# A change to a kernel

A Trainium2 kernel in raw Bass. Each change is traced through the code before it is run; then its result is given, and at the end why.

## The kernel

This version passes the check below. Parts that the changes do not touch are left out, as marked.

~~~python
from contextlib import ExitStack
import concourse.bass as bass
from concourse import mybir
ALU = mybir.AluOpType
ACT = mybir.ActivationFunctionType
# ... lines 6 to 11 stand in the diff
TOPK = 6
NGRP = 8
TOPG = 4
CAP = 64
# ... lines 16 to 28 stand in the diff
    assert 2 * CAP == P
    CH = 512
    NC = T // CH
# ... lines 32 to 42 stand in the diff
        def sb(name, shape, dt=F32):
            return ctx.enter_context(nc.sbuf_tensor(name, shape, dt))
# ... lines 45 to 70 stand in the diff
        st = sb("st", [P, NT, 6])
        mv = sb("mv", [P, NT, 2])
        rstd = sb("rstd", [P, NT])
# ... lines 74 to 82 stand in the diff
            o += n
            return cst[:, o - n:o]
        ident = cut(P)
        lower = cut(NGRP * NGRP)
        ones = cut(L)
        parity = cut(2)
# ... lines 89 to 97 stand in the diff
            at += n
            return SCR[:, at - n:at]
        sco = take(NT * E).rearrange("p (t e) -> p t e", e=E)
        scb = take(NT * E).rearrange("p (t e) -> p t e", e=E)
        msk = take(NT * (E + 2)).rearrange("p (t e) -> p t e", e=E + 2)
# ... lines 103 to 106 left out
        keyA = take(HT)
# ... lines 108 to 111 left out
        wsum = take(NT)
        wrec = take(NT)
# ... lines 114 to 120 stand in the diff
        gT = take(KD * CH).rearrange("p (k t) -> p k t", k=KD)
        ug = take(KD * CH).rearrange("p (k t) -> p k t", k=KD)
# ... lines 123 to 129 stand in the diff
        psR = [ctx.enter_context(nc.psum_tensor(f"psR{b}", [P, 512], F32)) for b in range(2)]
        YR = 2 * T + 2 * P
        table = nc.dram_tensor("table", [T, XGW], F32)
# ... lines 133 to 138 stand in the diff
        A_full = [sem(f"A_full{b}") for b in range(2)]
        A_free = [sem(f"A_free{b}") for b in range(2)]
        C_full = [sem(f"C_full{b}") for b in range(2)]
        C_free = [sem(f"C_free{b}") for b in range(2)]
        dve_step = sem("dve_step")
# ... lines 144 to 146 left out
        xn_ready = sem("xn_ready")
        xt_ready = sem("xt_ready")
        xn_stored = sem("xn_stored")
# ... lines 150 to 159 left out
        idx_ready = sem("idx_ready")
        hid_ready = sem("hid_ready")
# ... lines 162 to 184 stand in the diff
        NPAIR = NT // 2
        T_ln = [0, NPAIR + NP, 2 * NPAIR + NP]
        T_ex = [NPAIR, 3 * NPAIR + NP]
        UP = NC * HB
        NA = 3 + 2 * KD * 2 - 2 + 0
        ATT_A = 1 + 3 * KD
        A_up = [0, UP + NP + NC * ATT_A]
        A_ex = [UP, 2 * UP + NP + NC * ATT_A]
        A_att = UP + NP
        C_dn = [0, NPAIR + NP + NPAIR]
        C_ex = [NPAIR, 3 * NPAIR + NP]
# ... lines 196 to 202 stand in the diff
        plane_t = [pl[0:2 * T, :].rearrange("(t p c) d -> p t (c d)", p=P, c=2) for pl in planes]
# ... lines 204 to 245 stand in the diff
                        pass
                    for c in range(CHAINS):
                        sp.dma_start(PL[:, b, :, 2 * c:2 * c + 2, :],
# ... lines 249 to 293 stand in the diff
                for i in range(NP):
# ... lines 295 to 343 stand in the diff
                    n = C_dn[f] + c * TC // 2 + q
                    if n >= 2:
                        pe.wait_ge(C_free[n % 2], n // 2)
                    for j in range(2):
                        tt = (2 * q + j) * P
                        for h in range(HB):
                            mm = pe.matmul(psC[n % 2][:, j * D:(j + 1) * D], HID[:, c % 2, h, tt:tt + P], sd[:, h, :],
                                           start=(h == 0), stop=(h == HB - 1))
                    mm.then_inc(C_full[n % 2], 1)
            def mask_T(f):
# ... lines 354 to 357 left out
                mm.then_inc(maskT_ready, 1)
            def key_slots(f):
                pe.wait_ge(slots_ready, f + 1)
                for h in range(2):
                    mm = pe.matmul(psR[1][h * CAP:(h + 1) * CAP, 0:NP], lstB[0:E, 0:CAP], sel[0:E, h * NP:(h + 1) * NP],
                                   start=True, stop=True)
# ... lines 364 to 387 stand in the diff
                w = (n * 2) // EW
                pe.wait_ge(h_ready, n + 1)
                u = C_ex[f] + i
                pe.wait_ge(C_free[u % 2], u // 2)
                for s in range(2):
                    e = (2 * i + s) % EW
# ... lines 394 to 401 stand in the diff
                mask_T(f)
                down(f, 0)
# ... lines 404 to 416 left out
            def attention(c):
                n = [A_att + c * ATT_A]
                def slot():
                    u = n[0]
# ... lines 421 to 475 stand in the diff
        def _(act):
            steps = [0]
            def link(ins):
# ... lines 479 to 491 stand in the diff
                for h in range(HB):
                    n = A_up[f] + c * HB + h
                    act.wait_ge(*full(A_full, n))
# ... lines 495 to 497 left out
                    act.nop().then_inc(A_free[n % 2], 1)
                    act.activation(HID[:, c % 2, h, :], HID[:, c % 2, h, :], ACT.Square).then_inc(hid_ready, 1)
            def shared_out(f, c):
# ... lines 501 to 511 stand in the diff
                    ins = act.activation(sco[:, h * 8:(h + 1) * 8, :],
                                         psR[h][:, :].rearrange("p (t e) -> p t e", e=E), ACT.Sigmoid)
                    ins.then_inc(scores_ready, 1)
# ... lines 515 to 522 left out
                def relu(i):
# ... lines 524 to 528 left out
                    act.activation(RH[:, n % 3, :], psA[u % 2][:, 0:P], ACT.Relu).then_inc(relu_ready, 1)
                    act.wait_ge(relu_ready, n + 1)
                    act.nop().then_inc(A_free[u % 2], 1)
                def gated(i):
                    n = f * NP + i
                    u = C_ex[f] + i
# ... lines 535 to 547 stand in the diff
                        gated(s - 1)
            def attention(c):
                n = A_att + c * ATT_A
                act.wait_ge(*full(A_full, n))
# ... lines 552 to 562 stand in the diff
                    u = n + 1 + r
                    act.wait_ge(*full(A_full, u))
                    act.activation(gT[:, r, :], psA[u % 2][:, :], ACT.Sigmoid, bias=bg2[:, r:r + 1]).then_inc(gT_ready, 1)
# ... lines 566 to 580 stand in the diff
            steps = [0]
            def link(ins):
                steps[0] += 1
                ins.then_inc(dve_step, 1)
                dve.wait_ge(dve_step, steps[0])
            def stats(ln, g):
# ... lines 587 to 589 left out
                for j in range(g * TC, (g + 1) * TC):
                    ins = dve.bn_aggr(mv[:, j, :], st[:, j, :])
                link(ins)
                s = mv[:, g * TC:(g + 1) * TC, 1]
                dve.tensor_scalar(s, s, EPS, None, ALU.add).then_inc(mean_var, 1)
# ... lines 595 to 615 stand in the diff
                NG = NT * NGRP
# ... lines 617 to 636 left out
                B = [P, NT, NGRP, NGRP]
# ... lines 638 to 657 left out
                dve.tensor_scalar(maskb[:, :, :, :].rearrange("p t h e -> p h t e"),
                                  rep[:, :, 0:E].rearrange("p (h t) e -> p h t e", h=2), FAR, None, ALU.is_equal).then_inc(mask_ready, 1)
# ... lines 660 to 665 left out
                link(dve.tensor_scalar(wrec, wrec, ROUTE_SCALE * HALF, None, ALU.mult))
# ... lines 667 to 673 stand in the diff
                    if r < CAP // 8 - 1:
                        link(dve.match_replace(b, lst[:, r * 8:(r + 1) * 8], a, 0.0))
                        a, b = b, a
                dve.nop().then_inc(list_split, 1)
# ... lines 678 to 693 left out
                dve.nop().then_inc(idx_ready, 1)
            def experts(f):
                def xd(i):
                    n = f * NP + i
                    u = T_ex[f] + i
                    dve.wait_ge(*full(T_full, u))
# ... lines 700 to 710 stand in the diff
                    dve.nop().then_inc(T_free[u % 2], 1)
                def square(i):
                    n = f * NP + i
                    dve.wait_ge(relu_ready, n + 1)
                    if n >= 3:
# ... lines 716 to 722 stand in the diff
                        square(s - 1)
            def combine(f, g):
# ... lines 725 to 732 stand in the diff
                    if c < 2 * CHAINS - 1 or f == 0:
                        link(ins)
                if f:
                    ins.then_inc(x_final, 1)
                    dve.wait_ge(x_final, g + 1)
                dve.nop().then_inc(plane_used, 1)
            def attention(c):
                n = A_att + c * ATT_A
                dve.wait_ge(gT_ready, KD * (c + 1))
                for z, (dst, b) in enumerate(((ug, bu), (vg, bv))):
                    for r in range(KD):
# ... lines 744 to 747 left out
                        dve.nop().then_inc(A_free[u % 2], 1)
                        dve.nop().then_inc(uv_used, 1)
                for r in range(KD):
                    for s in range(SEQ):
                        ins = dve.tensor_tensor_scan(cum[:, r, s * L:(s + 1) * L], ones, ug[:, r, s * L:(s + 1) * L],
                                                     0.0, ALU.mult, ALU.add)
                link(ins)
# ... lines 755 to 769 stand in the diff
                    j = c * TC + 2 * q
                    dve.wait_ge(*full(C_full, u))
                    link(dve.tensor_tensor(X[:, j:j + 2, :], X[:, j:j + 2, :],
                                           psC[u % 2][:, :].rearrange("p (t d) -> p t d", d=D), ALU.add))
                    dve.nop().then_inc(C_free[u % 2], 1)
            for g in range(NC):
                dve.wait_ge(x_loaded[g], 16)
# ... lines 777 to 799 left out
def kernel(L0_attn_x, L0_attn_Wu, L0_attn_bu, L0_attn_Wv, L0_attn_bv, L0_attn_Wg1, L0_attn_bg1, L0_attn_Wg2,
# ... lines 801 to 805 left out
    def blocks(w):
        w = np.asarray(w)
        return np.ascontiguousarray(w.reshape(-1, P, w.shape[1]).transpose(1, 0, 2))
    x = np.asarray(L0_attn_x)
    B, L, D = x.shape
    T = B * L
    w1, w2 = np.asarray(L0_ffn_w1), np.asarray(L0_ffn_w2)
    E, I, _ = w1.shape
    KD = D // P
    w1l = w1.transpose(2, 0, 1).reshape(KD, P, E, I).transpose(1, 2, 0, 3).reshape(P, E, KD * I)
    w2l = w2.transpose(2, 0, 1)
    wexp = np.ascontiguousarray(np.concatenate([w1l, w2l], axis=2))
    col = lambda v: np.asarray(v).reshape(KD, P).T
# ... lines 819 to 825 stand in the diff
    lower = (np.arange(NGRP)[None, :] < np.arange(NGRP)[:, None]).astype(np.float32)
    NP = E // 2
    sel = np.zeros((P, 2, NP), np.float32)
    for e in range(E):
        sel[e, e % 2, e // 2] = 1
# ... lines 831 to 846 stand in the diff
    out = nc.dram_tensor("out", (T, D), F32, kind="ExternalOutput").ap()
# ... lines 848 to 850 left out
~~~

## The check

Each version is built for the chip and then run in the instruction-level simulator with its race detector on. The run must end, and the outputs must be finite and agree with the reference within bounds. A version can fail by a data race, a semaphore race, a deadlock, NaN or inf, wrong values, a read of memory that it has not written, or a refusal by the build. The simulator fills memory that was never written with NaN and refuses most reads of bytes that still belong to an earlier tile.

## Change 1, to the kernel above

~~~diff
--- before.py
+++ after.py
@@ -6,6 +6,7 @@
 AX = mybir.AxisListType
 F32 = mybir.dt.float32
 BF16 = mybir.dt.bfloat16
+F16 = mybir.dt.float16
 U32 = mybir.dt.uint32
 P = 128
 EPS = 1e-5
@@ -16,13 +17,14 @@
 ROUTE_SCALE = 2.5
 HALF = 0.5
 FAR = 1e30
-def build(nc, x, wexp, gate, ebias, sup, sdown, wu, wv, wg1, wg2, vecs, consts, out):
+PASSES = ((0, 0), (1, 0), (0, 1))
+def build(nc, x, wexp, ebias, wsplit, sdown, wu, wg2, convb, vecs, consts, keys, out):
     T, D = x.shape
     NT = T // P
     KD = D // P
     E = wexp.shape[1]
     I = P
-    SH = sup.shape[2]
+    SH = sdown.shape[1] * P
     HB = SH // P
     GS = E // NGRP
     NP = E // 2
@@ -32,11 +34,13 @@
     TC = CH // P
     L = 256
     SEQ = CH // L
-    DH = wg1.shape[2]
+    DH = wg2.shape[0]
     HT = T // 2
     CHAINS = 2
     EW = 4
-    WR = 4
+    WR = 3
+    XR = 8
+    SW = L + 2
     XGW = D + E
     NLN = 3
     with ExitStack() as ctx:
@@ -45,26 +49,29 @@
         def sem(name):
             return ctx.enter_context(nc.semaphore(name))
         X = sb("X", [P, NT, D])
-        XN = sb("XN", [P, NT, D])
-        XT = sb("XT", [P, KD, T])
-        S = sb("S", [P, NT, D])
+        XF = sb("XF", [P, TC, D])
+        XN = sb("XN", [P, NT, 2, D], F16)
+        XT = sb("XT", [P, 2, KD, T // L * SW + 2], F16)
+        S = sb("S", [P, 2, 2 * D])
         HID = sb("HID", [P, 2, HB, CH])
         W = sb("W", [P, WR, EW, KD * I + D])
-        XG = sb("XG", [P, 8, XGW])
-        XD = sb("XD", [P, 3, KD, P])
+        W1 = sb("W1", [P, 3, 2, EW, KD * I], F16)
+        XG = sb("XG", [P, XR, XGW])
+        XD = sb("XD", [P, 3, 2 * KD * P], F16)
         RH = sb("RH", [P, 3, P])
         HT2 = sb("HT2", [P, 3, P])
         YO = sb("YO", [P, 4, D])
         GC = sb("GC", [P, 4])
         GJ = sb("GJ", [P, 4, 2])
-        SCR = sb("SCR", [P, 12288])
-        su = sb("su", [P, KD, SH])
+        SCR = sb("SCR", [P, 10112])
+        raw = HID[:, :, :, :].rearrange("p a b c -> p (a b c)")[:, 0:wsplit.shape[1] + 3 * KD * P]
+        w16 = sb("w16", [P, 2, raw.shape[1]], F16)
         sd = sb("sd", [P, HB, D])
-        gw = sb("gw", [P, KD, E])
         eb = sb("eb", [P, E])
         wus = sb("wus", [P, KD, D])
-        wvs = sb("wvs", [P, KD, D])
-        wg1s = sb("wg1s", [P, KD, DH])
+        cbs = sb("cbs", [1, D])
+        cb16 = sb("cb16", [1, 2, D], F16)
+        one16 = sb("one16", [1, P], F16)
         wg2s = sb("wg2s", [DH, D])
         vec = sb("vec", [P, vecs.shape[1]])
         cst = sb("cst", [P, consts.shape[1]])
@@ -74,9 +81,11 @@
         mh = sb("mh", [P, TC])
         maskb = sb("maskb", [P, NT // 2, 2, E], BF16)
         identb = sb("identb", [P, P], BF16)
+        ident16 = sb("ident16", [P, P], F16)
+        keyrow = sb("keyrow", [P, HT])
         gidx = sb("gidx", [P, NP], U32)
         sidx = sb("sidx", [P, NP], U32)
-        zero = sb("zero", [P, 512])
+        zero = sb("zero", [P, 256])
         o = 0
         def cut(n):
             nonlocal o
@@ -89,9 +98,22 @@
         half = cut(1)
         slotno = cut(1)
         sel = cut(2 * NP)
-        keyrow = cut(HT)
-        bu, bv, bg2, cb, cw0, cw1, cw2 = (vec[:, KD * i:KD * (i + 1)] for i in range(7))
-        bg1 = vec[0:DH, 7 * KD:7 * KD + 1]
+        bu, bv, bg2 = (vec[:, KD * i:KD * (i + 1)] for i in range(3))
+        cw = [vec[:, KD * i:KD * (i + 1)] for i in range(3, 6)]
+        bg1 = vec[0:DH, 6 * KD:6 * KD + 1]
+        o = 0
+        def half_of(n):
+            nonlocal o
+            o += KD * n
+            return w16[:, :, o - KD * n:o].rearrange("p h (k n) -> p h k n", k=KD)
+        gw, su, wu16, wv16, wg16 = half_of(E), half_of(SH), half_of(D), half_of(D), half_of(DH)
+        assert o == wsplit.shape[1]
+        diag = w16[:, :, o:].rearrange("p h (j k n) -> p h j k n", j=3, k=KD)
+        def tokens(half, k, t, n, shift=0):
+            b = t // L * SW + 2 + t % L + shift
+            if n <= L:
+                return XT[:, half, k, b:b + n]
+            return XT[:, half, k, b:b + n // L * SW].rearrange("p (s l) -> p s l", l=SW)[:, :, 0:L]
         at = 0
         def take(n):
             nonlocal at
@@ -114,7 +136,7 @@
         lst = take(P)
         lstA = take(P)
         lstB = take(P)
-        assert at <= 12288
+        assert at <= 10112
         PL = SCR[:, 0:2 * TC * CHAINS * 2 * D].rearrange("p (b t c d) -> p b t c d", b=2, t=TC, d=D)
         at = 0
         hA = take(CH)
@@ -123,7 +145,6 @@
         vg = take(KD * CH).rearrange("p (k t) -> p k t", k=KD)
         cum = take(KD * CH).rearrange("p (k t) -> p k t", k=KD)
         go = take(2 * KD * CH).rearrange("p (b k t) -> p b k t", b=2, k=KD)
-        cv = take(2 * KD * CH).rearrange("p (b k t) -> p b k t", b=2, k=KD)
         psT = [ctx.enter_context(nc.psum_tensor(f"psT{b}", [P, 512], F32)) for b in range(2)]
         psA = [ctx.enter_context(nc.psum_tensor(f"psA{b}", [P, 512], F32)) for b in range(2)]
         psC = [ctx.enter_context(nc.psum_tensor(f"psC{b}", [P, 512], F32)) for b in range(2)]
@@ -133,6 +154,16 @@
         planes = [nc.dram_tensor(f"plane{c}", [YR, D], F32) for c in range(CHAINS)]
         x_loaded = [sem(f"x_loaded{g}") for g in range(NC)]
         const_loaded = sem("const_loaded")
+        raw_loaded = sem("raw_loaded")
+        late_loaded = sem("late_loaded")
+        diag_made = sem("diag_made")
+        hi_made = sem("hi_made")
+        lo_made = sem("lo_made")
+        xf_ready = sem("xf_ready")
+        xhi_ready = sem("xhi_ready")
+        shared_added = sem("shared_added")
+        w_hi = sem("w_hi")
+        w_split = sem("w_split")
         w_loaded = [sem(f"w_loaded{b}") for b in range(WR)]
         T_full = [sem(f"T_full{b}") for b in range(2)]
         T_free = [sem(f"T_free{b}") for b in range(2)]
@@ -162,23 +193,19 @@
         shared_ready = sem("shared_ready")
         planes_zero = [sem(f"planes_zero{c}") for c in range(CHAINS)]
         const_made = sem("const_made")
-        gathered = [sem(f"gathered{b}") for b in range(8)]
+        gathered = [sem(f"gathered{b}") for b in range(XR)]
         xd_ready = sem("xd_ready")
         gc_ready = sem("gc_ready")
         relu_ready = sem("relu_ready")
         h_ready = sem("h_ready")
         yo_ready = sem("yo_ready")
-        mm1_done = sem("mm1_done")
-        mm2_done = sem("mm2_done")
         scattered = [sem(f"scattered{c}") for c in range(CHAINS)]
         plane_loaded = [sem(f"plane_loaded{b}") for b in range(2)]
         plane_used = sem("plane_used")
         hA_ready = sem("hA_ready")
         gT_ready = sem("gT_ready")
         uv_used = sem("uv_used")
-        cv_first = sem("cv_first")
         go_ready = sem("go_ready")
-        cv_ready = sem("cv_ready")
         att_out = sem("att_out")
         x_final = sem("x_final")
         out_stored = sem("out_stored")
@@ -196,7 +223,8 @@
         C_att = NPAIR + NP
         def full(sems, n):
             return sems[n % 2], n // 2 + 1
-        NCONST = 12
+        def scatters(f, i, c):
+            return f * len(range(c, NP, CHAINS)) + len(range(c, i, CHAINS))
         x_t = x.rearrange("(t p) d -> p t d", p=P)
         out_t = out.rearrange("(t p) d -> p t d", p=P)
         table_t = table[:, :].rearrange("(t p) w -> p t w", p=P)
@@ -204,42 +232,53 @@
         block = ctx.enter_context(nc.Block())
         @block.sync
         def _(sp):
-            loads = [(cst[:, :], consts), (vec[:, :], vecs), (gw[:, :, :], gate), (eb[:, :], ebias),
-                     (su[:, :, :], sup), (sd[:, :, :], sdown), (wus[:, :, :], wu), (wvs[:, :, :], wv),
-                     (wg1s[:, :, :], wg1), (wg2s[:, :], wg2)]
             sp.dma_start(X[:, 0:TC, :], x_t[:, 0:TC, :]).then_inc(x_loaded[0], 16)
-            for dst, src in loads[:4]:
-                sp.dma_start(dst, src).then_inc(const_loaded, 16)
-            for g in range(1, NC):
+            sp.dma_start(cst[:, :], consts).then_inc(const_loaded, 16)
+            sp.dma_start(vec[:, :], vecs).then_inc(const_loaded, 16)
+            sp.dma_start(X[:, TC:2 * TC, :], x_t[:, TC:2 * TC, :]).then_inc(x_loaded[1], 16)
+            sp.dma_start(raw[:, 0:wsplit.shape[1]], wsplit).then_inc(raw_loaded, 16)
+            sp.dma_start(cbs[:, :], convb).then_inc(raw_loaded, 16)
+            for g in range(2, NC):
                 sp.dma_start(X[:, g * TC:(g + 1) * TC, :], x_t[:, g * TC:(g + 1) * TC, :]).then_inc(x_loaded[g], 16)
-            for dst, src in loads[4:]:
-                sp.dma_start(dst, src).then_inc(const_loaded, 16)
+            for dst, src in ((eb[:, :], ebias), (sd[:, :, :], sdown), (keyrow[:, :], keys), (wus[:, :, :], wu),
+                             (wg2s[:, :], wg2)):
+                sp.dma_start(dst, src).then_inc(late_loaded, 16)
+            def clear_planes(f):
+                if f == 0:
+                    sp.wait_ge(const_made, 1)
+                for c in range(CHAINS):
+                    for b in range(2 * (f > 0)):
+                        sp.wait_ge(plane_loaded[b], 16 * CHAINS * (NC // 2))
+                    dst = planes[c][:, :].rearrange("(p r) d -> p r d", p=P)
+                    sp.dma_start(dst, zero[:, None, :].to_broadcast([P, YR // P, D])).then_inc(planes_zero[c], 16)
             def load_weights(f, q):
                 n = f * (E // EW) + q
                 if n >= WR:
-                    sp.wait_ge(mm2_done, (n - WR + 1) * (EW // 2))
+                    b, a = divmod(n - WR, E // EW)
+                    sp.wait_ge(*full(C_full, C_ex[b] + (a + 1) * EW // 2 - 1))
+                    sp.wait_ge(w_split, n - WR + 1)
                 sp.dma_start(W[:, n % WR, :, :], wexp[:, q * EW:(q + 1) * EW, :]).then_inc(w_loaded[n % WR], 16)
             for f in range(2):
                 for g in range(NC):
                     sp.wait_ge(xn_ready, (2 * f * NC) + g + 1)
                     sp.dma_start(table_t[:, g * TC:(g + 1) * TC, 0:D],
-                                 XN[:, g * TC:(g + 1) * TC, :]).then_inc(xn_stored, 16)
+                                 XN[:, g * TC:(g + 1) * TC, :, :].rearrange("p t h d -> p t (h d)").bitcast(F32)
+                                 ).then_inc(xn_stored, 16)
+                for q in range(WR):
+                    load_weights(f, q)
                 if f == 0:
-                    for q in range(WR):
-                        load_weights(f, q)
+                    clear_planes(0)
                 sp.wait_ge(gates_ready, f + 1)
                 sp.dma_start(table_t[:, :, D:XGW], tB.rearrange("p (t e) -> p t e", e=E)).then_inc(gates_stored, 16)
                 sp.wait_ge(list_split, f + 1)
                 sp.dma_start(lst[0:CAP, CAP:P], lst[CAP:P, 0:CAP]).then_inc(list_joined, 16)
-                for q in range(WR if f == 0 else 0, E // EW):
+                for q in range(WR, E // EW):
                     load_weights(f, q)
-                if f == 0:
-                    pass
                 for g in range(NC):
                     n = f * NC + g
                     b = n % 2
                     for c in range(CHAINS):
-                        sp.wait_ge(scattered[c], 16 * (f + 1) * (NP // CHAINS))
+                        sp.wait_ge(scattered[c], 16 * scatters(f, NP, c))
                     if g >= 2:
                         sp.wait_ge(plane_used, n - 1)
                     elif f == 0:
@@ -249,45 +288,53 @@
                                      plane_t[c][:, g * TC:(g + 1) * TC, :].rearrange("p t (c d) -> p t c d", c=2)
                                      ).then_inc(plane_loaded[b], 16)
                 if f == 0:
-                    pass
+                    clear_planes(1)
             for g in range(NC):
                 sp.wait_ge(x_final, g + 1)
                 sp.dma_start(out_t[:, g * TC:(g + 1) * TC, :], X[:, g * TC:(g + 1) * TC, :]).then_inc(out_stored, 16)
             sp.wait_ge(out_stored, 16 * NC)
         @block.gpsimd
         def _(pool):
-            pool.memset(mh[:, :], -0.5).then_inc(const_made, 1)
             pool.memset(zero[:, :], 0.0).then_inc(const_made, 1)
-            pool.memset(XG[:, :, :], 0.0).then_inc(const_made, 1)
-            pool.wait_ge(const_made, 3)
+            pool.memset(mh[:, :], -0.5)
+            pool.memset(one16[:, :], 1.0)
+            pool.memset(XT[:, :, :, :], 0.0).then_inc(const_made, 1)
+            pool.wait_ge(const_made, 2)
             def roots(ln, g):
                 pool.wait_ge(mean_var, ln * NC + g + 1)
                 pool.tensor_tensor(rstd[:, g * TC:(g + 1) * TC], mv[:, g * TC:(g + 1) * TC, 1], mh[:, :],
                                    ALU.pow).then_inc(rstd_ready, 1)
-            def clear_planes(f):
-                for c in range(CHAINS):
-                    if f:
-                        for b in range(2):
-                            pool.wait_ge(plane_loaded[b], 16 * CHAINS * (NC // 2))
-                    dst = planes[c][:, :].rearrange("(p r) d -> p (r d)", p=P).rearrange("p (n k) -> p n k", k=512)
-                    pool.dma_start(dst, zero[:, None, :].to_broadcast([P, YR * D // P // 512, 512])
-                                   ).then_inc(planes_zero[c], 16)
+            def low_half(ln, g):
+                pool.wait_ge(xhi_ready, ln * NC + g + 1)
+                pool.tensor_tensor(XN[:, g * TC:(g + 1) * TC, 1, :], XF[:, :, :], XN[:, g * TC:(g + 1) * TC, 0, :],
+                                   ALU.subtract).then_inc(xn_ready, 1)
             for g in range(NC):
                 roots(0, g)
+                if g == 1:
+                    pool.wait_ge(hi_made, 2)
+                    pool.tensor_tensor(w16[:, 1, :], raw, w16[:, 0, :], ALU.subtract).then_inc(lo_made, 1)
+                    pool.tensor_tensor(cb16[:, 1, :], cbs[:, :], cb16[:, 0, :], ALU.subtract).then_inc(lo_made, 1)
+                low_half(0, g)
+            pool.memset(XG[:, :, :], 0.0).then_inc(const_made, 1)
+            pool.wait_ge(const_made, 3)
             for f in range(2):
-                clear_planes(f)
+                for q in range(NPAIR):
+                    n = f * NPAIR + q
+                    pool.wait_ge(shared_ready, n + 1)
+                    xs = X[:, 2 * q:2 * q + 2, :].rearrange("p t d -> p (t d)")
+                    pool.tensor_tensor(xs, xs, S[:, n % 2, :], ALU.add).then_inc(shared_added, 1)
                 pool.wait_ge(idx_ready, f + 1)
                 pool.wait_ge(xn_stored, 16 * NC * (f + 1))
                 pool.wait_ge(gates_stored, 16 * (f + 1))
                 def gather(i):
                     n = f * NP + i
-                    if n >= 8:
-                        pool.wait_ge(*full(T_full, T_ex[f] + i - 8) if i >= 8 else full(T_full, T_ex[0] + NP - 8 + i))
-                        pool.wait_ge(gc_ready, n - 7)
-                    pool.indirect_dma_start(XG[:, n % 8, :], None, table[:, :],
+                    if n >= XR:
+                        pool.wait_ge(*full(T_full, T_ex[f] + i - XR if i >= XR else T_ex[0] + NP - XR + i))
+                        pool.wait_ge(gc_ready, n - XR + 1)
+                    pool.indirect_dma_start(XG[:, n % XR, :], None, table[:, :],
                                             bass.IndirectOffsetOnAxis(ap=gidx[:, i:i + 1], axis=0),
-                                            bounds_check=T - 1, oob_is_err=False).then_inc(gathered[n % 8], 16)
-                for i in range(8):
+                                            bounds_check=T - 1, oob_is_err=False).then_inc(gathered[n % XR], 16)
+                for i in range(XR):
                     gather(i)
                 for c in range(CHAINS):
                     pool.wait_ge(planes_zero[c], 16 * (f + 1))
@@ -295,49 +342,53 @@
                     n = f * NP + i
                     pool.wait_ge(yo_ready, n + 1)
                     c = i % CHAINS
-                    m = f * (NP // CHAINS) + i // CHAINS
+                    m = scatters(f, i, c)
                     if m:
                         pool.wait_ge(scattered[c], 16 * m)
                     pool.indirect_dma_start(planes[c][:, :], bass.IndirectOffsetOnAxis(ap=sidx[:, i:i + 1], axis=0),
                                             YO[:, n % 4, :], None, bounds_check=YR - 1, oob_is_err=True,
                                             compute_op=ALU.add).then_inc(scattered[c], 16)
-                    if i + 8 < NP:
-                        gather(i + 8)
+                    if i + XR < NP:
+                        gather(i + XR)
                 if f == 0:
                     for ln in (1, 2):
                         for g in range(NC):
                             roots(ln, g)
+                            low_half(ln, g)
         @block.tensor
         def _(pe):
-            pe.wait_ge(const_loaded, 16 * 10)
-            def layernorm_T(ln, g, logits):
+            def products(out, lhsT, rhs, ks, first=True, last=True):
+                todo = [(a, b, k) for a, b in PASSES for k in range(ks)]
+                for i, (a, b, k) in enumerate(todo):
+                    mm = pe.matmul(out, lhsT(a, k), rhs(b, k), start=first and i == 0, stop=last and i == len(todo) - 1)
+                return mm
+            def layernorm_T(ln, g):
                 pe.wait_ge(xn_ready, ln * NC + g + 1)
                 for q in range(g * TC // 2, (g + 1) * TC // 2):
                     n = T_ln[ln] + q
                     if n >= 2:
                         pe.wait_ge(T_free[n % 2], n // 2)
-                    for j in range(2):
+                    pt = psT[n % 2][:, :].bitcast(F16)
+                    for h in range(2):
                         for k in range(KD):
-                            mm = pe.transpose(psT[n % 2][:, k * 2 * P + j * P:k * 2 * P + (j + 1) * P],
-                                              XN[:, 2 * q + j, k * P:(k + 1) * P], ident)
+                            for j in range(2):
+                                b = ((h * KD + k) * 2 + j) * P
+                                mm = pe.transpose(pt[:, b:b + P], XN[:, 2 * q + j, h, k * P:(k + 1) * P], ident16[:, :])
                     mm.then_inc(T_full[n % 2], 1)
             def logits(f, g):
                 for q in range(g * TC // 2, (g + 1) * TC // 2):
                     pe.wait_ge(xt_ready, 2 * f * NPAIR + q + 1)
                     for j in (2 * q, 2 * q + 1):
-                        for k in range(KD):
-                            mm = pe.matmul(psR[j // 8][:, j % 8 * E:(j % 8 + 1) * E], XT[:, k, j * P:(j + 1) * P],
-                                           gw[:, k, :], start=(k == 0), stop=(k == KD - 1))
+                        mm = products(psR[j // 8][:, j % 8 * E:(j % 8 + 1) * E], lambda h, k: tokens(h, k, j * P, P),
+                                      lambda h, k: gw[:, h, k, :], KD)
                     mm.then_inc(logits_ready, 1)
             def up(f, c):
                 for h in range(HB):
                     n = A_up[f] + c * HB + h
                     if n >= 2:
                         pe.wait_ge(A_free[n % 2], n // 2)
-                    for k in range(KD):
-                        mm = pe.matmul(psA[n % 2][:, :], su[:, k, h * P:(h + 1) * P], XT[:, k, c * CH:(c + 1) * CH],
-                                       start=(k == 0), stop=(k == KD - 1))
-                    mm.then_inc(A_full[n % 2], 1)
+                    products(psA[n % 2][:, :], lambda a, k: su[:, a, k, h * P:(h + 1) * P],
+                             lambda b, k: tokens(b, k, c * CH, CH), KD).then_inc(A_full[n % 2], 1)
             def down(f, c):
                 pe.wait_ge(hid_ready, f * UP + (c + 1) * HB)
                 for q in range(TC // 2):
@@ -364,24 +415,25 @@
                 mm.then_inc(keyslot_ready, 1)
             def turn(f, i):
                 n = f * NP + i
-                pe.wait_ge(gathered[n % 8], 16 * (n // 8 + 1))
+                pe.wait_ge(gathered[n % XR], 16 * (n // XR + 1))
                 u = T_ex[f] + i
                 pe.wait_ge(T_free[u % 2], u // 2)
-                for k in range(KD):
-                    mm = pe.transpose(psT[u % 2][:, k * P:(k + 1) * P], XG[:, n % 8, k * P:(k + 1) * P], ident)
+                pt, rows = psT[u % 2][:, :].bitcast(F16), XG[:, n % XR, 0:D].bitcast(F16)
+                for b in range(2 * KD):
+                    mm = pe.transpose(pt[:, b * P:(b + 1) * P], rows[:, b * P:(b + 1) * P], ident16[:, :])
                 mm.then_inc(T_full[u % 2], 1)
             def first(f, i):
                 n = f * NP + i
                 w = (n * 2) // EW
-                pe.wait_ge(w_loaded[w % WR], 16 * (w // WR + 1))
+                pe.wait_ge(w_split, w + 1)
                 pe.wait_ge(xd_ready, n + 1)
                 u = A_ex[f] + i
                 pe.wait_ge(A_free[u % 2], u // 2)
                 for s in range(2):
                     e = (2 * i + s) % EW
-                    for k in range(KD):
-                        mm = pe.matmul(psA[u % 2][:, s * CAP:(s + 1) * CAP], W[:, w % WR, e, k * I:(k + 1) * I],
-                                       XD[:, n % 3, k, s * CAP:(s + 1) * CAP], start=(k == 0), stop=(k == KD - 1))
+                    mm = products(psA[u % 2][:, s * CAP:(s + 1) * CAP],
+                                  lambda a, k: W1[:, w % 3, a, e, k * I:(k + 1) * I],
+                                  lambda b, k: XD[:, n % 3, (b * KD + k) * P + s * CAP:(b * KD + k) * P + (s + 1) * CAP], KD)
                 mm.then_inc(A_full[u % 2], 1)
             def second(f, i):
                 n = f * NP + i
@@ -394,8 +446,6 @@
                     mm = pe.matmul(psC[u % 2][s * CAP:(s + 1) * CAP, 0:D], HT2[:, n % 3, s * CAP:(s + 1) * CAP],
                                    W[:, w % WR, e, KD * I:], start=True, stop=True)
                 mm.then_inc(C_full[u % 2], 1)
-                pe.wait_ge(C_full[u % 2], u // 2 + 1)
-                pe.nop().then_inc(mm2_done, 1)
             def ffn(f):
                 up(f, 0)
                 up(f, 1)
@@ -421,55 +471,56 @@
                     n[0] += 1
                     pe.wait_ge(A_free[u % 2], u // 2)
                     return u
-                for k in range(KD * (c == 0)):
-                    pass
                 pe.wait_ge(xt_ready, NPAIR + (c + 1) * TC // 2)
                 u = slot()
-                for k in range(KD):
-                    mm = pe.matmul(psA[u % 2][0:DH, :], wg1s[:, k, :], XT[:, k, c * CH:(c + 1) * CH],
-                                   start=(k == 0), stop=(k == KD - 1))
-                mm.then_inc(A_full[u % 2], 1)
+                products(psA[u % 2][0:DH, :], lambda a, k: wg16[:, a, k, :], lambda b, k: tokens(b, k, c * CH, CH),
+                         KD).then_inc(A_full[u % 2], 1)
                 pe.wait_ge(hA_ready, c + 1)
                 for r in range(KD):
                     u = slot()
                     pe.matmul(psA[u % 2][:, :], wg2s[:, r * P:(r + 1) * P], hA[0:DH, :],
                               start=True, stop=True).then_inc(A_full[u % 2], 1)
-                for w in (wus, wvs):
+                for w in (wu16, wv16):
                     for r in range(KD):
                         u = slot()
-                        for k in range(KD):
-                            mm = pe.matmul(psA[u % 2][:, :], w[:, k, r * P:(r + 1) * P], XT[:, k, c * CH:(c + 1) * CH],
-                                           start=(k == 0), stop=(k == KD - 1))
-                        mm.then_inc(A_full[u % 2], 1)
+                        products(psA[u % 2][:, :], lambda a, k: w[:, a, k, r * P:(r + 1) * P],
+                                 lambda b, k: tokens(b, k, c * CH, CH), KD).then_inc(A_full[u % 2], 1)
             def att_project(c):
                 pe.wait_ge(go_ready, c + 1)
-                pe.wait_ge(cv_ready, c + 1)
                 for q in range(TC // 2):
                     u = C_att + c * TC // 2 + q
                     pe.wait_ge(C_free[u % 2], u // 2)
                     for j in range(2):
                         tt = (2 * q + j) * P
+                        for h in range(2):
+                            pe.matmul(psC[u % 2][:, j * D:(j + 1) * D], one16[:, :], cb16[:, h, :],
+                                      start=(h == 0), stop=False)
                         for k in range(KD):
-                            pe.matmul(psC[u % 2][:, j * D + k * P:j * D + (k + 1) * P],
-                                      cv[:, c % 2, k, tt:tt + P], ident, start=(k == 0), stop=False)
+                            for tap in range(3):
+                                products(psC[u % 2][:, j * D + k * P:j * D + (k + 1) * P],
+                                         lambda a, _: tokens(a, k, c * CH + tt, P, tap - 1),
+                                         lambda b, _: diag[:, b, tap, k, :], 1, False, False)
                         for r in range(KD):
                             mm = pe.matmul(psC[u % 2][:, j * D:(j + 1) * D], go[:, c % 2, r, tt:tt + P],
                                            wus[:, r, :], start=False, stop=(r == KD - 1))
                     mm.then_inc(C_full[u % 2], 1)
-            pe.wait_ge(dve_step, 1)
+            pe.wait_ge(dve_step, 2)
             for g in range(NC):
-                layernorm_T(0, g, True)
+                layernorm_T(0, g)
+                if g == 0:
+                    pe.wait_ge(lo_made, 2)
                 logits(0, g)
+            pe.wait_ge(late_loaded, 16 * 5)
             ffn(0)
             for g in range(NC):
-                layernorm_T(1, g, False)
+                layernorm_T(1, g)
             for c in range(NC + 2):
                 if c < NC:
                     attention(c)
                 if 1 <= c <= NC:
                     att_project(c - 1)
                 if c >= 2:
-                    layernorm_T(2, c - 2, True)
+                    layernorm_T(2, c - 2)
                     logits(1, c - 2)
             ffn(1)
         @block.scalar
@@ -479,13 +530,15 @@
                 steps[0] += 1
                 ins.then_inc(act_step, 1)
                 act.wait_ge(act_step, steps[0])
-            act.wait_ge(const_loaded, 16 * 10)
+            def high_half(ln, g):
+                act.wait_ge(xf_ready, ln * NC + g + 1)
+                act.activation(XN[:, g * TC:(g + 1) * TC, 0, :], XF[:, :, :], ACT.Copy).then_inc(xhi_ready, 1)
             def xt_copy(ln, g):
                 for q in range(g * TC // 2, (g + 1) * TC // 2):
                     n = T_ln[ln] + q
                     act.wait_ge(*full(T_full, n))
-                    act.activation(XT[:, :, q * 2 * P:(q + 1) * 2 * P],
-                                   psT[n % 2][:, :].rearrange("p (k t) -> p k t", k=KD), ACT.Copy).then_inc(xt_ready, 1)
+                    act.copy(XT[:, :, :, q * SW + 2:(q + 1) * SW].rearrange("p h k l -> p (h k) l").bitcast(F32),
+                             psT[n % 2][:, :].rearrange("p (a t) -> p a t", a=2 * KD)).then_inc(xt_ready, 1)
                     act.wait_ge(xt_ready, ln * NPAIR + q + 1)
                     act.nop().then_inc(T_free[n % 2], 1)
             def hidden(f, c):
@@ -501,11 +554,12 @@
                 for q in range(TC // 2):
                     n = C_dn[f] + c * TC // 2 + q
                     act.wait_ge(*full(C_full, n))
-                    j = c * TC + 2 * q
-                    link(act.activation(S[:, j:j + 2, :], psC[n % 2][:, :].rearrange("p (t d) -> p t d", d=D),
-                                        ACT.Copy, scale=HALF))
+                    z = f * NPAIR + c * TC // 2 + q
+                    if z >= 2:
+                        act.wait_ge(shared_added, z - 1)
+                    act.activation(S[:, z % 2, :], psC[n % 2][:, :], ACT.Copy, scale=HALF).then_inc(shared_ready, 1)
+                    act.wait_ge(shared_ready, z + 1)
                     act.nop().then_inc(C_free[n % 2], 1)
-                act.nop().then_inc(shared_ready, 1)
             def ffn(f):
                 act.wait_ge(logits_ready, (f + 1) * NPAIR)
                 for h in range(2):
@@ -535,13 +589,24 @@
                     act.wait_ge(*full(C_full, u))
                     act.wait_ge(gc_ready, n + 1)
                     if n >= 4:
-                        m = (n - 4) // CHAINS + 1
-                        act.wait_ge(scattered[i % CHAINS], 16 * m)
+                        b, a = divmod(n - 4, NP)
+                        act.wait_ge(scattered[a % CHAINS], 16 * (scatters(b, a, a % CHAINS) + 1))
                     act.activation(YO[:, n % 4, :], psC[u % 2][:, 0:D], ACT.Copy, scale=GC[:, n % 4:n % 4 + 1]
                                    ).then_inc(yo_ready, 1)
                     act.wait_ge(yo_ready, n + 1)
                     act.nop().then_inc(C_free[u % 2], 1)
+                def weights_hi(q):
+                    m = f * (E // EW) + q
+                    act.wait_ge(w_loaded[m % WR], 16 * (m // WR + 1))
+                    if m >= 3:
+                        b, a = divmod(m - 3, E // EW)
+                        act.wait_ge(*full(A_full, A_ex[b] + (a + 1) * EW // 2 - 1))
+                    act.activation(W1[:, m % 3, 0, :, :], W[:, m % WR, :, 0:KD * I], ACT.Copy).then_inc(w_hi, 1)
+                weights_hi(0)
+                weights_hi(1)
                 for s in range(NP + 1):
+                    if s % 2 == 0 and s // 2 + 2 < E // EW:
+                        weights_hi(s // 2 + 2)
                     if s < NP:
                         relu(s)
                     if s >= 1:
@@ -552,11 +617,6 @@
                 act.activation(hA[0:DH, :], psA[n % 2][0:DH, :], ACT.Relu, bias=bg1).then_inc(hA_ready, 1)
                 act.wait_ge(hA_ready, c + 1)
                 act.nop().then_inc(A_free[n % 2], 1)
-                for k in range(KD):
-                    if c >= 2 and k == 0:
-                        act.wait_ge(*full(C_full, C_att + (c - 1) * TC // 2 - 1))
-                    act.activation(cv[:, c % 2, k, :], XT[:, k, c * CH:(c + 1) * CH], ACT.Identity,
-                                   bias=cb[:, k:k + 1], scale=cw1[:, k:k + 1]).then_inc(cv_first, 1)
                 if c >= 1:
                     act.wait_ge(uv_used, 4 * c)
                 for r in range(KD):
@@ -566,15 +626,30 @@
                     act.wait_ge(gT_ready, c * KD + r + 1)
                     act.nop().then_inc(A_free[u % 2], 1)
             for g in range(NC):
-                xt_copy(0, g)
+                high_half(0, g)
+                if g == 0:
+                    act.wait_ge(raw_loaded, 32)
+                    act.wait_ge(diag_made, 1)
+                    act.activation(w16[:, 0, :], raw, ACT.Copy).then_inc(hi_made, 1)
+                    act.activation(cb16[:, 0, :], cbs[:, :], ACT.Copy).then_inc(hi_made, 1)
+                    act.wait_ge(const_made, 2)
+                if g:
+                    xt_copy(0, g - 1)
+            xt_copy(0, NC - 1)
+            act.wait_ge(const_loaded, 32)
             ffn(0)
             for g in range(NC):
-                xt_copy(1, g)
+                high_half(1, g)
+                if g:
+                    xt_copy(1, g - 1)
+            xt_copy(1, NC - 1)
             for c in range(NC + 2):
                 if c < NC:
                     attention(c)
                 if c >= 2:
                     xt_copy(2, c - 2)
+                if 1 <= c <= NC:
+                    high_half(2, c - 1)
             ffn(1)
         @block.vector
         def _(dve):
@@ -595,21 +670,29 @@
             def normal(ln, g):
                 dve.wait_ge(rstd_ready, ln * NC + g + 1)
                 dve.wait_ge(mean_var, ln * NC + g + 1)
+                if ln * NC + g:
+                    dve.wait_ge(xn_ready, ln * NC + g)
                 if ln:
                     n = T_ln[ln - 1] + (g + 1) * TC // 2 - 1
                     dve.wait_ge(*full(T_full, n))
                     if ln == 1:
                         dve.wait_ge(xn_stored, 16 * NC)
-                for j in range(g * TC, (g + 1) * TC):
-                    ins = dve.tensor_scalar(XN[:, j, :], X[:, j, :], mv[:, j, 0:1], rstd[:, j:j + 1],
-                                            ALU.subtract, ALU.mult)
-                ins.then_inc(xn_ready, 1)
-            link(dve.memset(msk[:, :, E:E + 2], 2 * FAR))
-            dve.wait_ge(const_loaded, 16 * 10)
+                for j in range(TC):
+                    ins = dve.tensor_scalar(XF[:, j, :], X[:, g * TC + j, :], mv[:, g * TC + j, 0:1],
+                                            rstd[:, g * TC + j:g * TC + j + 1], ALU.subtract, ALU.mult)
+                ins.then_inc(xf_ready, 1)
+            dve.wait_ge(const_loaded, 32)
             link(dve.tensor_copy(identb[:, :], ident))
+            link(dve.tensor_copy(ident16[:, :], ident))
+            for j in range(3):
+                for k in range(KD):
+                    b = wsplit.shape[1] + (j * KD + k) * P
+                    ins = dve.tensor_scalar(raw[:, b:b + P], ident, cw[j][:, k:k + 1], None, ALU.mult)
+            ins.then_inc(diag_made, 1)
             def router(f):
                 v4 = lambda a: a.rearrange("p (t g s) -> p (t g) s", g=NGRP, s=GS)
                 dve.wait_ge(scores_ready, 2 * f + 2)
+                dve.wait_ge(late_loaded, 16 * 5)
                 link(dve.memset(msk[:, :, E:E + 2], 2 * FAR))
                 link(dve.tensor_tensor(scb[:, :, :], sco[:, :, :], eb[:, None, :].to_broadcast([P, NT, E]), ALU.add))
                 a = scb[:, :, :].rearrange("p t (g s) -> p (t g) s", s=GS)
@@ -667,7 +750,7 @@
                 dve.tensor_tensor(t3(tB), t3(tC), wrec[:, :, None].to_broadcast([P, NT, E]), ALU.mult
                                   ).then_inc(gates_ready, 1)
                 dve.wait_ge(maskT_ready, f + 1)
-                link(dve.tensor_tensor(keyA, psR[0][:, :].bitcast(BF16), keyrow, ALU.mult))
+                link(dve.tensor_tensor(keyA, psR[0][:, :].bitcast(BF16), keyrow[:, :], ALU.mult))
                 a, b = keyA, keyB
                 for r in range(CAP // 8):
                     link(dve.max(lst[:, r * 8:(r + 1) * 8], a))
@@ -700,11 +783,10 @@
                     if n >= 3:
                         m = A_ex[f] + i - 3 if i >= 3 else A_ex[0] + NP - 3 + i
                         dve.wait_ge(*full(A_full, m))
-                    dve.tensor_copy(XD[:, n % 3, :, :], psT[u % 2][:, 0:D].rearrange("p (k s) -> p k s", k=KD)
-                                    ).then_inc(xd_ready, 1)
+                    dve.tensor_copy(XD[:, n % 3, :].bitcast(F32), psT[u % 2][:, 0:KD * P]).then_inc(xd_ready, 1)
                     if n >= 4:
                         dve.wait_ge(yo_ready, n - 3)
-                    dve.tensor_tensor_reduce(out=GJ[:, n % 4, :], in0=XG[:, n % 8, D + 2 * i:D + 2 * i + 2], in1=parity,
+                    dve.tensor_tensor_reduce(out=GJ[:, n % 4, :], in0=XG[:, n % XR, D + 2 * i:D + 2 * i + 2], in1=parity,
                                              scale=1.0, scalar=0.0, op0=ALU.mult, op1=ALU.add,
                                              accum_out=GC[:, n % 4:n % 4 + 1]).then_inc(gc_ready, 1)
                     dve.wait_ge(xd_ready, n + 1)
@@ -716,7 +798,16 @@
                         m = C_ex[f] + i - 3 if i >= 3 else C_ex[0] + NP - 3 + i
                         dve.wait_ge(*full(C_full, m))
                     dve.tensor_tensor(HT2[:, n % 3, :], RH[:, n % 3, :], RH[:, n % 3, :], ALU.mult).then_inc(h_ready, 1)
+                def weights_lo(q):
+                    m = f * (E // EW) + q
+                    dve.wait_ge(w_hi, m + 1)
+                    dve.tensor_tensor(W1[:, m % 3, 1, :, :], W[:, m % WR, :, 0:KD * I], W1[:, m % 3, 0, :, :],
+                                      ALU.subtract).then_inc(w_split, 1)
+                weights_lo(0)
+                weights_lo(1)
                 for s in range(NP + 1):
+                    if s % 2 == 0 and s // 2 + 2 < E // EW:
+                        weights_lo(s // 2 + 2)
                     if s < NP:
                         xd(s)
                     if s >= 1:
@@ -725,8 +816,7 @@
                 n = f * NC + g
                 b = n % 2
                 gs = slice(g * TC, (g + 1) * TC)
-                dve.wait_ge(shared_ready, f * NC + g + 1)
-                link(dve.tensor_tensor(X[:, gs, :], X[:, gs, :], S[:, gs, :], ALU.add))
+                dve.wait_ge(shared_added, f * NPAIR + (g + 1) * TC // 2)
                 dve.wait_ge(plane_loaded[b], 16 * CHAINS * (n // 2 + 1))
                 for c in range(2 * CHAINS):
                     ins = dve.tensor_tensor(X[:, gs, :], X[:, gs, :], PL[:, b, :, c, :], ALU.add)
@@ -755,15 +845,6 @@
                 if c >= 2:
                     dve.wait_ge(*full(C_full, C_att + (c - 1) * TC // 2 - 1))
                 dve.tensor_tensor(go[:, c % 2, :, :], cum[:, :, :], vg[:, :, :], ALU.mult).then_inc(go_ready, 1)
-                dve.wait_ge(cv_first, KD * (c + 1))
-                for k in range(KD):
-                    xv = XT[:, k, c * CH:(c + 1) * CH].rearrange("p (s l) -> p s l", l=L)
-                    t = cv[:, c % 2, k, :].rearrange("p (s l) -> p s l", l=L)
-                    link(dve.scalar_tensor_tensor(out=t[:, :, 1:L], in0=xv[:, :, 0:L - 1], scalar=cw0[:, k:k + 1],
-                                                  in1=t[:, :, 1:L], op0=ALU.mult, op1=ALU.add))
-                    link(dve.scalar_tensor_tensor(out=t[:, :, 0:L - 1], in0=xv[:, :, 1:L], scalar=cw2[:, k:k + 1],
-                                                  in1=t[:, :, 0:L - 1], op0=ALU.mult, op1=ALU.add))
-                dve.nop().then_inc(cv_ready, 1)
             def att_residual(c):
                 for q in range(TC // 2):
                     u = C_att + c * TC // 2 + q
@@ -819,7 +900,7 @@
     cw = np.asarray(L0_attn_conv_w)[:, 0, :]
     bg1 = np.asarray(L0_attn_bg1)
     vecs = np.ascontiguousarray(np.concatenate(
-        [col(L0_attn_bu), col(L0_attn_bv), col(L0_attn_bg2), col(L0_attn_conv_b),
+        [col(L0_attn_bu), col(L0_attn_bv), col(L0_attn_bg2),
          col(cw[:, 0]), col(cw[:, 1]), col(cw[:, 2]),
          np.pad(bg1, (0, P - bg1.size)).reshape(P, 1)], axis=1))
     p = np.arange(P)
@@ -831,16 +912,18 @@
     keyrow = T - (p[:, None] // E * (T // 2) + np.arange(T // 2)[None, :])
     consts = np.ascontiguousarray(np.concatenate(
         [np.eye(P), np.broadcast_to(lower.reshape(1, -1), (P, NGRP * NGRP)), np.ones((P, L)),
-         np.stack([p < CAP, p >= CAP], 1), (p >= CAP)[:, None], p[:, None], sel.reshape(P, -1), keyrow],
+         np.stack([p < CAP, p >= CAP], 1), (p >= CAP)[:, None], p[:, None], sel.reshape(P, -1)],
         axis=1).astype(np.float32))
     arrays = {
         "x": np.ascontiguousarray(x.reshape(T, D)), "wexp": wexp,
-        "gate": blocks(np.asarray(L0_ffn_gate_w).T),
         "ebias": np.ascontiguousarray(np.broadcast_to(np.asarray(L0_ffn_e_bias)[None, :], (P, E))),
-        "sup": blocks(np.asarray(L0_ffn_shared_up_w).T), "sdown": blocks(np.asarray(L0_ffn_shared_down_w).T),
-        "wu": blocks(np.asarray(L0_attn_Wu).T), "wv": blocks(np.asarray(L0_attn_Wv).T),
-        "wg1": blocks(np.asarray(L0_attn_Wg1).T), "wg2": np.ascontiguousarray(np.asarray(L0_attn_Wg2).T),
-        "vecs": vecs, "consts": consts,
+        "wsplit": np.ascontiguousarray(np.concatenate(
+            [blocks(np.asarray(w).T).reshape(P, -1) for w in
+             (L0_ffn_gate_w, L0_ffn_shared_up_w, L0_attn_Wu, L0_attn_Wv, L0_attn_Wg1)], axis=1)),
+        "sdown": blocks(np.asarray(L0_ffn_shared_down_w).T),
+        "wu": blocks(np.asarray(L0_attn_Wu).T), "wg2": np.ascontiguousarray(np.asarray(L0_attn_Wg2).T),
+        "convb": np.ascontiguousarray(np.asarray(L0_attn_conv_b).reshape(1, D)),
+        "vecs": vecs, "consts": consts, "keys": np.ascontiguousarray(keyrow.astype(np.float32)),
     }
     nc = bacc.Bacc("TRN2", target_bir_lowering=False, num_devices=1)
     args = [nc.dram_tensor(n, a.shape, mybir.dt.from_np(a.dtype), kind="ExternalInput").ap() for n, a in arrays.items()]
~~~

### Trace

1. Hunks in order.
- Constants and signature: F16, PASSES, WR 4→3, XR=8, SW=L+2.
- Buffers: XF (fp32 staging), XN and XT as fp16 halves, S as two slots, W with 3 slots, W1 with 3 slots, XD in fp16, SCR 10112, `raw` aliasing HID, w16, cb16, one16, ident16, keyrow, zero 256.
- Views: gw, su, wu16, wv16, wg16, diag, and `tokens`; cv is gone.
- Semaphores: raw_loaded, late_loaded, diag_made, hi_made, lo_made, xf_ready, xhi_ready, shared_added, w_hi, w_split added; mm1_done, mm2_done, cv_first, cv_ready removed.
- Sync: new load order, clear_planes moved here, load_weights now waits on C_full and w_split.
- Pool: low halves, the shared add, XR gathers.
- PE: `products`, fp16 transposes, convolution by diag.
- ACT: high halves, fp32-viewed XT copy, weights_hi.
- DVE: XF, diag, weights_lo, combine without the S add.
- Host: new arrays.

2. Sizes. psR holds eight blocks of E in 512 columns over two banks, so E=64, NT=16, T=2048, NC=4, TC=4, NPAIR=8, NP=32. With D=256, KD=2 and I=128. E//EW = 16 weight groups, each serving two expert pairs.

3. Space. With HB=4 the large tiles are X 16384, XF 4096, XN 16384, XT 16528, S 4096, HID 16384, W 24576, W1 12288, XG 10240, XD 3072, RH+HT2 3072, YO 4096, SCR 40448, w16 12288 (if DH=64) and keyrow 4096. With the rest this is near 204500 bytes against about 208 KiB (212992). SH and DH are not printed, so this is an estimate; it shows no overflow. PL needs 8192 of SCR and the attention views 512+4*1024+2048=6656; both fit.

4. Is `raw` safe although it is HID? DMA and DVE write disjoint columns; ACT waits `raw_loaded, 32` and `diag_made, 1`; Pool waits `hi_made, 2`; PE waits `lo_made, 2` before logits and so before `up`. ACT writes HID only after A_full from `up`. The order is complete.

5. Start-up. DVE `normal(0,1)` waits xn_ready 1, given by Pool low_half(0,0), which needs xhi_ready 1 from ACT high_half(0,0). Pool at g=1 issues roots(0,1) first, then waits hi_made 2. ACT gives that after diag_made, which DVE produces before its g loop. ACT then waits const_made 2, from the first Pool memsets. No cycle appears. XF reuse is guarded by `dve.wait_ge(xn_ready, ln * NC + g)`.

6. Transpose and copy. `pt` is 1024 fp16 columns in one bank; b runs from 0 to 7*128, each output 128 wide, with even and aligned runs as the Trainium skill's PSUM page requires for 2-byte transposes. The ACT copy reads fp32 words and writes XT from column q*258+2, a 4-byte boundary. For c=3 `tokens` starts at 6*258+2=1550 and spans 516, ending at 2066, the exact width. XT pads come from the Pool memset, ordered by ACT's `const_made, 2`.

7. Shared add. z=0,1 free; z=2 waits shared_added 1, so slot 0 was consumed. Pool waits shared_ready n+1 before reading. DVE combine waits shared_added 4(/2 per chunk: 2, 4, 6, 8). This closes.

8. Weight ring. The question is whether the three-slot W lets the split run two groups ahead. Sync loads groups 0, 1, 2 freely. For n=3: `b, a = divmod(0, 16)` = (0, 0), then `sp.wait_ge(*full(C_full, C_ex[b] + (a + 1) * EW // 2 - 1))`, that is C_ex[0]+1 = 9, which is C_full[1] ≥ 5. It also waits w_split 1.
C_full[1] gets four increments from `down` (n=1, 3, 5, 7). The fifth is second(0,1), with u=9. So group 3 loads only after second(0,1).

9. What second(0,1) needs: `pe.wait_ge(h_ready, n + 1)` = 2. h_ready is raised only by `square`, so square(1) must have run.

10. DVE expert loop by hand, f=0. Before the loop: weights_lo(0), weights_lo(1). s=0: `s // 2 + 2` = 2, weights_lo(2), then xd(0). s=1: xd(1), square(0); h_ready = 1. s=2: weights_lo(3) comes first, then xd(2), then square(1). weights_lo(3) starts with `dve.wait_ge(w_hi, m + 1)` = 4.

11. ACT loop by hand. weights_hi(0), weights_hi(1); s=0: weights_hi(2), relu(0); s=1: relu(1), gated(0); s=2: weights_hi(3) first, waiting `w_loaded[0]` ≥ 16 * 2 = 32. Its increment comes only from the load of group 3. w_hi stays at 3 until then.

12. Closing the ring: load 3 waits second(0,1); second(0,1) waits square(1); square(1) stands behind weights_lo(3) on DVE; weights_lo(3) waits w_hi 4; weights_hi(3) waits load 3. Could another increment satisfy C_full[1] ≥ 5? The next ones on that parity are from second(0,3) onward, later on the in-order PE. Could square(1) be issued earlier? `if s >= 1: square(s - 1)` fixes it to s=2, after the weight line. Could w_hi reach 4 otherwise? Only weights_hi increments it. With four slots the wait would have fallen on a later group, but WR = 3 puts group 3 in slot 0. The cycle has no exit.

13. Remaining places, briefly. W1 slot reuse waits A_full of A_ex[b]+2a+1, the last reader of group m-3, which is right. XR gathers keep the earlier distances of 8. clear_planes writes YR//P = 34 rows of 256 per partition from zero[256], which matches. att_project opens the D columns with the bias matmul and adds the taps without start, so the bits stay set. No earlier fault is found.

14. Weighing: everything up to the first experts looks ordered. In the first expert phase, ACT and DVE stop at s=2, and PE and sync stop too, on every schedule. The forecast is that the run hangs there, before any output is stored.

Verdict before the run: it deadlocks (chance of passing: 4 in 100).

### Result

The version deadlocked.

~~~text
DeadlockException: Deadlock detected!
simulate(): machine quiescent with 9 timeline(s) still parked — deadlock:
  Core 0: PE waits for DVE, DVE waits for ACT, ACT waits for SP, SP waits for PE.
  Core 0: PE is stuck at I-1396 (EventSemaphore, just before kernel.py:363): xd_ready (Sem161) is 2 and must be >= 3. DVE I-5404 (TensorCopy, kernel.py:786) would add 1, but comes 1 instruction after I-5402, where DVE is stuck; 61 more instructions would add to it.
  Core 0: DVE is stuck at I-5402 (TensorTensor, kernel.py:804): w_hi (Sem113) is 3 and must be >= 4. ACT I-4110 (Activation, kernel.py:604) would add 1, but comes 1 instruction after I-4109, where ACT is stuck; 28 more instructions would add to it.
  Core 0: ACT is stuck at I-4109 (EventSemaphore, just before kernel.py:604): w_loaded0 (Sem115) is 16 and must be >= 32. SP I-85 (DMACopy, kernel.py:260) would add 16, but comes 1 instruction after I-84, where SP is stuck; 9 more instructions would add to it.
  Core 0: SP is stuck at I-84 (EventSemaphore, just before kernel.py:260): C_full1 (Sem127) is 4 and must be >= 5. PE I-1412 (Matmult, kernel.py:446) would add 1, but comes 15 instructions after I-1396, where PE is stuck; 39 more instructions would add to it.
  Core 0: PL is stuck at I-317 (RegisterMove, just before kernel.py:348): yo_ready (Sem165) is 1 and must be >= 2. ACT I-4117 (Activation, kernel.p
~~~

## Trying a fix

Steps 8 to 12 found this fault. SP lacks C_full1 5 at I-84, ACT lacks w_loaded0 32 at I-4109, DVE lacks w_hi 4 at I-5402, and PE lacks xd_ready 3 at I-1396, ahead of I-1412. Splitting group a + 2 must follow square(2a - 1) and gated(2a - 1).

~~~diff
--- before.py
+++ after.py
@@ -606,10 +606,10 @@
                 weights_hi(1)
                 for s in range(NP + 1):
-                    if s % 2 == 0 and s // 2 + 2 < E // EW:
-                        weights_hi(s // 2 + 2)
                     if s < NP:
                         relu(s)
                     if s >= 1:
                         gated(s - 1)
+                    if s % 2 == 0 and s // 2 + 2 < E // EW:
+                        weights_hi(s // 2 + 2)
             def attention(c):
                 n = A_att + c * ATT_A
@@ -807,10 +807,10 @@
                 weights_lo(1)
                 for s in range(NP + 1):
-                    if s % 2 == 0 and s // 2 + 2 < E // EW:
-                        weights_lo(s // 2 + 2)
                     if s < NP:
                         xd(s)
                     if s >= 1:
                         square(s - 1)
+                    if s % 2 == 0 and s // 2 + 2 < E // EW:
+                        weights_lo(s // 2 + 2)
             def combine(f, g):
                 n = f * NC + g
~~~

At s = 2, DVE now issues xd(2) and square(1) before it waits for w_hi 4, so PE can finish first(0, 2) and second(0, 1), and SP can load group 3. Group 3 is first read by first(0, 6), well after the split. Waits, counts and space are unchanged, and WR stays 3. The remaining risk is a second fault in the later expert, attention or second-pass code, which the deadlock kept from running. Chance of passing: 82 in 100.

The patched version passed the check.

The run confirms the repair in the simulator; the patched version was not run on a chip. It cures the cycle and keeps the lookahead of two groups, but each later split starts after its step's own work. "must follow square(2a - 1) and gated(2a - 1)" is half right: the load needs second(2a - 1), hence the square, but not that gated call. No run tested either hunk alone.

## Why change 1 failed

The rule comes from the code: in each pass the failing version converts group m, from m=3 on, at s=2m-4, before square(2m-5) of that same step, yet the group's load needs second(2m-5). Before the change only PE waited for the weights, in first(2m), and no load stood in front of work on ACT or DVE.

A chip would hang too (not run): the waits are plain semaphore waits, and the Trainium skill's page on debugging hangs names an unsatisfiable set of waits as a cause.

The trace in hindsight. The forecast was right; steps 8, 10, 11 and 12 decided it. Step 12 closed the ring through h_ready and square(1). That dependency is real, but PE stops earlier, in first(0,2), because xd(2) stands behind the same weights_lo(3). The PE loop that puts first(0,2) ahead of second(0,1) is left out of the print. Step 3 rested on guessed HB and DH; the program reached simulation, so space is settled. The first run also passed the start-up of step 5. The patched version settles the doubts of steps 4, 6, 7 and 13 for the simulator.

To carry over. When a conversion stage that waits for a ring's loads is prefetched in the in-order streams that also carry the work freeing the ring's slots, compute for the first reused slot which iteration frees it, and check that on no engine the prefetch stands before work that this freeing needs, directly or through another engine's queue order.
